# Decoder block with self-attention, cross-attention and gated feed-forward over four batches

A Trainium2 kernel in raw Bass, and a series of changes to it. Each change is traced through the code, then its result is given.

The kernel walks steps `s` from `FIRST` to `END`, each with eight slots, and every engine emits its own share of each step; 32 groups of four heads follow `ORDER`, self-attention (`s`) or cross-attention (`c`). TensorE computes scores into `s_bank`, turns probabilities through `t_bank` or an idle `m_bank`, accumulates values in `pv_bank`, and runs the projection and feed-forward jobs in `m_bank` slots that `plan()` assigns. ACT and DVE empty the banks, mostly as high and low parts for three-product matmuls, while Pool scales probabilities, finishes layer-norm factors and splits feed-forward weights. SP loads weights, inputs and `stack`, and carries the residual through `xres` and `x2`. Only counted semaphores order the engines, and `res2`, `f_xln` and `res1` are allocated over the released ring `cx`.

## The inputs

The reference program's inputs, by name, type and shape:

~~~text
x: float32 [4, 512, 512]
ctx_2048: float32 [4, 512, 512]
L0_attn_q_w: float32 [512, 512]
L0_attn_q_b: float32 [512]
L0_attn_k_w: float32 [512, 512]
L0_attn_k_b: float32 [512]
L0_attn_v_w: float32 [512, 512]
L0_attn_v_b: float32 [512]
L0_attn_o_w: float32 [512, 512]
L0_attn_o_b: float32 [512]
L0_ffn_W_up: float32 [512, 512]
L0_ffn_W_down: float32 [512, 512]
L0_ffn_W_gate: float32 [8, 512]
L0_ffn_W_expert: float32 [512, 512]
~~~

## The kernel

This version passes the check below. Parts that the changes do not touch are left out, as marked.

~~~python
from contextlib import ExitStack
import concourse.bass as bass
from concourse import mybir
ALU = mybir.AluOpType
ACT = mybir.ActivationFunctionType
F32 = mybir.dt.float32
F32R = mybir.dt.float32r
BF16 = mybir.dt.bfloat16
B, T, D, NH = 4, 512, 512, 16
HD = D // NH
PART = 128
NT = T // PART
KC = D // PART
PAIRS = NH // 2
NE = 8
SCALE = HD ** -0.5
EPS = 1e-5
MASKED = -1.0e38
BIG = 3.0e38
RS = 3 * HD
OFF = [PART * q * (q + 1) // 2 for q in range(NT + 1)]
T_ACT, T_DVE = (0, 1, 4, 5), (2, 3, 6, 7)
QL, QH, KH, KL = range(4)
def f32(ap):
    return ap.bitcast(F32)
def wait_alone(eng, sem, value, passed):
    eng.wait_ge(sem, value)
    eng.sem_inc(passed, 1)
def need(eng, sem, value):
    if value > 0:
        eng.wait_ge(sem, value)
NPS, NGS = B * PAIRS, B * KC
NP, NG = 2 * NPS, 2 * NGS
FIRST = -4
ORDER = "s" * 14 + "cscscc" + "c" * 12
IS_SELF = [k == "s" for k in ORDER]
RANK = [ORDER[:G].count(ORDER[G]) for G in range(NG)]
SELF_AT = [G for G in range(NG) if IS_SELF[G]]
CROSS_AT = [G for G in range(NG) if not IS_SELF[G]]
SELF_END = 2 * SELF_AT[-1] + 3
WQ, WK, WV, WO = range(4)
UP, EXPERT, DOWN, HID = WV, WQ, WK, WO
GSTEPS = NT + 5
GATE_AT, UP_AT, TURN_AT, EXP_AT, DOWN_AT, UNITS = 8, 12, 13, 28, 44, 60
RING = 6
L_PV = {KC * b - 3: b for b in range(1, B)}
NS, NTB = 3, 2
FEED = tuple(PAIRS * (PAIRS * (f + B + 1) + 2) + 4 + 4 * (f // 2) for f in range(B))
def own(G):
    return 0 <= G < NG and IS_SELF[G]
def other(G):
    return 0 <= G < NG and not IS_SELF[G]
def own_rank(P):
    return 2 * RANK[P // 2] + P % 2
def feed_start(f):
    return FEED[f]
def stats_slots(j):
    z = PAIRS * PAIRS * (j - 1)
    if j <= B:
        z -= 2 * PAIRS if j == B else 0
        return [z - 8, z - 7, z, z + 1]
    if j == B + 2:
        return [z + 24, z + 25, z + 28, z + 29]
    return [z + 17, z + 20, z + 24, z + 25] if j == B + 1 else [z - 7, z - 3, z + 1, z + 5]
def norm_slots(j):
    z = PAIRS * PAIRS * (j - 1)
    if j < B:
        return [z + 16, z + 17, z + 24, z + 25]
    if j == B:
        return [z + 2, z + 3, z + 5, z + 6]
    if j <= B + 2:
        return [z + 32, z + 33, z + 36, z + 37]
    return [z + 28, z + 29, z + 32, z + 33]
def f_stats_slots(f):
    z = PAIRS * (PAIRS * (f + B + 1) + 1)
    return [z + 1, z + 2, z + 4, z + 5]
def f_norm_slots(f):
    z = PAIRS * (PAIRS * (f + B + 1) + 2)
    return [z, z + 1, z + 2, z + 3]
END = (feed_start(B - 1) + UNITS) // PAIRS + 1
def plan():
    jobs = []
    def put(key, step, slot, slots, held=0):
        jobs.append((PAIRS * step + slot, slots, held, key))
    for n, G in enumerate(SELF_AT):
        put(("Q", n), 2 * G - 4, 4 if n and n % KC == 0 else 0, 4)
        put(("K", n), 2 * G - 3, 0, 4)
    for b in range(B):
        for t in range(NT):
            if b:
                put(("V", b, t), PAIRS * b - 3 + t, 4, 4)
                if t:
                    put(("L", b, t), PAIRS * b - 5, 4 + t + t // 3, 1)
            else:
                put(("V", b, t), t - 2, 4, 4)
            if b == B - 1:
                put(("O", b, t), SELF_END + t, 0, 4)
            elif b == B - 2:
                put(("O", b, t), (25, 28, 29, 31)[t], 4 * (t // 3), 4)
            else:
                put(("O", b, t), PAIRS * (b + 1) + 1 + t, 4 if t < 2 else 0, 4)
    for f in range(B):
        u = feed_start(f)
        put(("FG", f), 0, u + GATE_AT, 4, 3)
        for m in range(KC):
            if f < B - 1:
                put(("FL", f, m), 0, u + 1 + 2 * m, 1)
            put(("FU", f, m), 0, u + UP_AT + 4 * m, 4)
            put(("FE", f, m), 0, u + EXP_AT + 4 * m, 4)
            put(("FD", f, m), 0, u + DOWN_AT + 4 * m, 4)
    jobs.sort(key=lambda job: job[0])
    last, free = [None] * 2, [-10 ** 6] * 2
    bank_of, before, running, ended = {}, {}, {}, {}
    for z, slots, held, key in jobs:
        n = free.index(min(free))
        assert free[n] <= z
        bank_of[key], before[key] = n, last[n]
        last[n], free[n] = key, z + slots + held
        for part in range(slots):
            running.setdefault(z + part, []).append((key, part))
        ended.setdefault(z + slots, []).append(key)
    for b in range(1, B):
        z, key = PAIRS * (PAIRS * b - 5) + 4, ("L", b, 0)
        bank_of[key] = 2
        running.setdefault(z, []).append((key, 0))
        ended.setdefault(z + 1, []).append(key)
    for m in range(KC):
        key = ("FL", B - 1, m)
        bank_of[key] = 3 + m
        ended.setdefault(feed_start(B - 1) + 2 + m, []).append(key)
    spans = [sorted((z, z + slots + held, key) for z, slots, held, key in jobs if bank_of[key] == n) for n in range(2)]
    users = {n: [(z, end, key) for z, end, key in spans[n]] for n in range(2)}
    latest = {("t", n): None for n in range(NTB)}
    stamp = {("t", n): -10 ** 6 + n for n in range(NTB)}
    turn_bank, turn_before = {}, {}
    for P in range(NP):
        for i in range(PAIRS):
            z = PAIRS * P + i
            choice = [("t", n) for n in range(NTB)]
            for n in range(2):
                if z > PAIRS and all(end + 2 <= z or start >= z + 4 for start, end, key in users[n] if key[0] != "T"):
                    choice.append(("m", n))
            at = {c: max([start for start, end, key in users[c[1]] if start < z], default=-10 ** 6) if c[0] == "m" else stamp[c]
                  for c in choice}
            best = min(choice, key=lambda c: at[c])
            turn_bank[P, i] = best
            if best[0] == "t":
# ... lines 148 to 160 left out
BANK_OF, BEFORE, RUNNING, ENDED, TURN_BANK, TURN_BEFORE = plan()
def decoder_block(nc, dram):
# ... lines 163 to 165 left out
    with ExitStack() as ctx:
        def sb(name, shape, dt=F32):
            return ctx.enter_context(nc.sbuf_tensor(name, shape, dt))
        def sem(name):
            return ctx.enter_context(nc.semaphore(name))
        def bank(name):
            return ctx.enter_context(nc.psum_tensor(name, [PART, T], F32))
# ... lines 173 to 175 left out
        xT_hi = sb("xT_hi", [PART, KC, T], F32R)
        xT_lo = sb("xT_lo", [PART, KC, T], F32R)
        stage = sb("stage", [PART, 2, 4, T], F32R)
        stack = sb("stack", [PART, 2, 2, 2, T], F32R)
        V = [sb("V0", [PART, NT, D]), sb("V1", [PART, NT, D])]
        xln = V[0]
        probs = sb("probs", [PART, 3, OFF[NT]])
        prob = [sb(f"prob{kb}", [PART, 4, T - PART * kb]) for kb in range(NT)]
        xt = sb("xt", [PART, NT, D])
        xres = sb("xres", [PART, NT, D])
        kraw = sb("kraw", [PART, 2, T])
        cv = sb("cv", [PART, 2, NT, PART])
        cn = sb("cn", [PART, T])
        row = sb("row", [PART, T])
        o_bias, lg = row, row
        ident = sb("ident", [PART, PART])
        mask = sb("mask", [PART, T])
        neg_half = sb("neg_half", [PART, NT])
        bias = sb("bias", [PART, 3, KC])
        g_raw = sb("g_raw", [PART, KC, NE])
        g_hi = sb("g_hi", [PART, KC, PART], F32R)
        g_lo = sb("g_lo", [PART, KC, PART], F32R)
# ... lines 198 to 213 left out
        with nc.sbuf_tensor("cx", [PART, RING, 2, T], F32R) as cx:
            pass
        res2, f_xln, res1 = sb("res2", [PART, NT, D]), sb("f_xln", [PART, NT, D]), sb("res1", [PART, NT, D])
        RES = [xt, res1, res2, xres]
        raw = [probs.rearrange("p h n -> p (h n)")[:, 0:KC * D].rearrange("p (c n) -> p c n", c=KC),
               prob[0], xres, V[1]]
        f_raw = {UP: V[1], EXPERT: V[1], DOWN: V[1]}
        s_bank = [bank(f"s{i}") for i in range(NS)]
        t_bank = [bank(f"t{i}") for i in range(NTB)]
        pv_bank = bank("pv")
        m_bank = [bank("m0"), bank("m1")]
        first_bank = [*m_bank, pv_bank, t_bank[0]]
        x_loaded = [sem(f"x_loaded{t}") for t in range(NT)]
        w_loaded = [[sem(f"w_loaded{i}{c}") for c in range(KC)] for i in range(4)]
        w_hi_done = [sem(f"w_hi_done{i}") for i in range(4)]
        w_lo_done = [sem(f"w_lo_done{i}") for i in range(4)]
        wq_rest = sem("wq_rest")
        f_loaded = {UP: sem("up_loaded"), EXPERT: sem("expert_loaded"), DOWN: sem("down_loaded")}
        f_hi_done, f_lo_done = sem("f_hi_done"), sem("f_lo_done")
        small_in, made = sem("small_in"), sem("made")
        g_loaded, g_cleared, g_hi_done, g_lo_done = sem("g_loaded"), sem("g_cleared"), sem("g_hi_done"), sem("g_lo_done")
        res_loaded, res_biased = sem("res_loaded"), sem("res_biased")
        x2_stored = [sem(f"x2_stored{b}") for b in range(B - 1)]
        v_loaded, y_stored = [sem("v_loaded0"), sem("v_loaded1")], sem("y_stored")
# ... lines 238 to 258 left out
        def copied(P, i):
            if i in T_ACT:
                return t_act, len(T_ACT) * P + T_ACT.index(i) + 1
            return t_dve, len(T_DVE) * P + T_DVE.index(i) + 1
        def emptied(key):
            kind, n, m = key if len(key) == 3 else (*key, 0)
            if kind == "T":
                return copied(n, m)
            return {"L": (lnt_lo, KC * n + m + 1), "Q": (q_lo, SELF_AT[n] + 1 if kind == "Q" else 0), "K": (k_lo, n + 1), "V": (v_out, NT * n + m + 1),
                    "O": (o_out, NT * n + m + 1), "FL": (fl_lo, KC * n + m + 1),
                    "FG": (gate_out, n + 1), "FU": (h_lo_done, KC * n + m + 1), "FE": (exp_out, NT * n + m + 1),
                    "FD": (y_done, NT * n + m + 1)}[kind]
        def score_tile(P, i):
            return s_bank[(PAIRS * P + i) % NS][:, 0:PART * (i % NT + 1)]
        def turned_tile(P, i):
            kind, n = TURN_BANK[P, i]
            return (t_bank if kind == "t" else m_bank)[n][:, 0:T - PART * (i % NT)]
        def out_bank(key):
            return [*m_bank, pv_bank, *s_bank, *t_bank][BANK_OF[key]]
        def chunk(c):
            return slice(PART * c, PART * c + PART)
        @block.sync
        def _(sp):
            def load_x(dst, src):
                for t in range(NT):
                    sp.dma_start(dst[:, t, :], src[:, t, :]).then_inc(x_loaded[t], 16)
            def load_stack(P):
                G = P // 2
                sp.wait_ge(q_lo, G + 1)
                sp.wait_ge(k_lo if IS_SELF[G] else ck_lo, RANK[G] + 1)
                for h in range(2):
                    need(sp, s_mm, PAIRS * (P - 2) + NT * (h + 1))
                    j = 2 * (P % 2) + h
                    src = stage[HD * j:HD * j + HD, G % 2]
                    for r, pick in enumerate((slice(QH, KH + 1), slice(QH, KL + 1, 2), slice(QL, KH + 1, 2))):
                        sp.dma_start(f32(stack[HD * r:HD * r + HD, P % 2, h, :, :]), f32(src[:, pick, :]))\
                            .then_inc(stack_in[P % 2][h], 16)
            def load_kraw(G):
                n = RANK[G]
                need(sp, ck_lo, n - 1)
                sp.dma_start(kraw[:, n % 2, :], ctx_k[n // KC, :, n % KC, :]).then_inc(kraw_in[n % 2], 16)
            def load_values(G):
                n = RANK[G]
                if n >= 2:
                    sp.wait_ge(pv_done, NT * (CROSS_AT[n - 2] + 1))
                sp.dma_start(cv[:, n % 2, :, :], ctx_v[n // KC][:, :, chunk(n % KC)]).then_inc(v_loaded[n % 2], 16)
            def load_weight(name, slot):
                sp.dma_start(f_raw[slot][:, :, :], dram[name].rearrange("(c p) n -> p c n", p=PART))\
                    .then_inc(f_loaded[slot], 16)
            load_x(xt, x_in[0])
            for i in (WQ, WK):
# ... lines 310 to 318 left out
            for s in range(FIRST, END):
                if 0 <= s + 2 < NP:
                    load_stack(s + 2)
                b, p = divmod(s, PAIRS)
                if p == 4 and b + 2 < B:
                    sp.wait_ge(lnt_mm, KC * (b + 2))
                    load_x(xt, x_in[b + 2])
                if s == 1:
                    sp.wait_ge(w_lo_done[WV], KC)
                    sp.dma_start(xres[:, :, :], x_in[0]).then_inc(res_loaded, 16)
                for n in range(1, B):
                    first = PAIRS * n + 5 if n < B - 1 else NPS + 1
                    if s == first:
                        sp.wait_ge(o_out, NT * n)
                        sp.dma_start(x2[n - 1], xres[:, :, :]).then_inc(x2_stored[n - 1], 16)
                    if s == first + 1:
                        sp.wait_ge(x2_stored[n - 1], 16)
                        sp.dma_start(xres[:, :, :], x_in[n]).then_inc(res_loaded, 16)
                if s == 20:
                    sp.wait_ge(lnt_mm, KC * B)
                    load_x(xt, x2[0])
                if s == 32:
                    sp.wait_ge(o_mm, NT * 3)
                    sp.wait_ge(x2_stored[1], 16)
                    load_x(res1, x2[1])
                if s % 2 == 0 and other(s // 2 + 3):
                    load_kraw(s // 2 + 3)
                if s % 2 == 1 and other((s + 1) // 2):
                    load_values((s + 1) // 2)
                if s == SELF_END:
                    sp.wait_ge(pv_done, NT * (SELF_AT[-1] + 1))
                    load_weight("upT", UP)
                if s == SELF_END + 3:
                    sp.wait_ge(f_lo_done, KC)
                    load_weight("expert", EXPERT)
                if s == SELF_END + 4:
                    sp.wait_ge(o_mm, NT * B)
                    sp.wait_ge(x2_stored[2], 16)
                    load_x(res2, x2[2])
                if s == SELF_END + 6:
                    sp.wait_ge(f_lo_done, 2 * KC)
                    load_weight("downT", DOWN)
                for f in range(B - 1):
                    if s == (feed_start(f) + UNITS) // PAIRS + 1:
                        sp.wait_ge(y_done, NT * (f + 1))
                        sp.dma_start(out[f], RES[f][:, :, :]).then_inc(y_stored, 16)
            for t in range(NT):
                sp.wait_ge(y_done, NT * (B - 1) + t + 1)
                sp.dma_start(out[B - 1][:, t, :], RES[B - 1][:, t, :]).then_inc(y_stored, 16)
            sp.wait_ge(y_stored, 16 * (B - 1 + NT))
        @block.tensor
        def _(pe):
            def scores(P, i):
                h, qb = divmod(i, NT)
                if qb == 0:
                    pe.wait_ge(stack_in[P % 2][h], 48 * (P // 2 + 1))
                need(pe, s_max, PAIRS * P + i - NS + 1)
                N = PART * (qb + 1)
                nc.tensor.matmul(score_tile(P, i), stack[0:RS, P % 2, h, 0, chunk(qb)],
                                 stack[0:RS, P % 2, h, 1, 0:N], start=True, stop=True).then_inc(s_mm, 1)
            def turn(P, i):
                h, kb = divmod(i, NT)
                if kb == 0:
                    if own(P // 2):
                        pe.wait_ge(p_done, PAIRS * own_rank(P) + NT * (h + 1))
                    else:
                        pe.wait_ge(p_exp, PAIRS * P + NT * (h + 1))
                if TURN_BEFORE[P, i] is not None:
                    pe.wait_ge(*emptied(TURN_BEFORE[P, i]))
                dst = turned_tile(P, i)
                for qb in range(kb, NT):
                    mm = nc.tensor.transpose(dst[:, chunk(qb - kb)],
                                             probs[:, (2 * P + h) % 3, OFF[qb] + PART * kb:OFF[qb] + PART * kb + PART],
                                             ident[:, :])
                mm.then_inc(t_mm, 1)
            def left(G):
                if IS_SELF[G]:
                    pe.wait_ge(cx_lo_done, RANK[G] + 1)
                else:
                    pe.wait_ge(c_mul, RANK[G] + 1)
            def values(G, kb):
                n = RANK[G]
                if kb == 0:
                    if G == 0:
                        pe.wait_ge(lnt_lo, KC)
                    if G in L_PV:
                        pe.wait_ge(lnt_lo, KC * L_PV[G] + 1)
                    if G > 0:
                        left(G - 1)
                    if other(G + 2):
                        pe.wait_ge(q_lo, G + 3)
                    if not IS_SELF[G]:
                        pe.wait_ge(v_loaded[n % 2], 16 * (n // 2 + 1))
                if IS_SELF[G]:
                    pe.wait_ge(v_out, NT * (n // KC) + kb + 1)
                    v = V[n // KC % 2][:, kb, chunk(n % KC)]
                else:
                    v = cv[:, n % 2, kb, :]
                pe.wait_ge(*copied(2 * G + 1, NT + kb))
                for j in range(4):
                    mm = nc.tensor.matmul(pv_bank[HD * j:HD * j + HD, PART * kb:T], v[:, HD * j:HD * j + HD],
                                          prob[kb][:, j, :], start=(kb == 0), stop=(kb == NT - 1))
                mm.then_inc(pv_done, 1)
            def three(dst, lhs, rhs, c):
                nc.tensor.matmul(dst, lhs[1], rhs[0], start=(c == 0), stop=False)
                nc.tensor.matmul(dst, lhs[0], rhs[1], start=False, stop=False)
                return nc.tensor.matmul(dst, lhs[0], rhs[0], start=False, stop=(c == KC - 1))
            def bank_for(key):
                if BANK_OF[key] == 2:
                    left(KC * key[1] - 4)
                elif BEFORE[key] is not None:
                    pe.wait_ge(*emptied(BEFORE[key]))
                else:
                    pe.wait_ge(lnt_lo, BANK_OF[key] + 1)
            def turn_x(dst, src, c):
                for t in range(NT):
                    mm = nc.tensor.transpose(dst[:, chunk(t)], src[:, t, chunk(c)], ident[:, :])
                return mm
            def fill(key, c):
# ... lines 438 to 442 left out
                if kind == "L":
                    if m == 0:
                        pe.wait_ge(ln_done, NT * (n + 1))
                    turn_x(dst, xt, m).then_inc(lnt_mm, 1)
                elif kind in ("Q", "K"):
                    w = WQ if kind == "Q" else WK
# ... lines 449 to 456 left out
                    if c == KC - 1:
                        mm.then_inc(q_mm if kind == "Q" else k_mm, 1)
                elif kind == "V":
                    if n == 0 and m == 0:
                        pe.wait_ge(w_lo_done[WV], c + 1)
                    mm = three(dst, (xT_hi[:, c, chunk(m)], xT_lo[:, c, chunk(m)]), (w_hi[:, WV, c, :], w_lo[:, WV, c, :]), c)
                    if c == KC - 1:
                        mm.then_inc(v_mm, 1)
                elif kind == "O":
                    if n == 0 and m == 0:
# ... lines 467 to 471 left out
                    if c == KC - 1:
                        mm.then_inc(o_mm, 1)
                elif kind == "FL":
                    if m == 0:
                        pe.wait_ge(f_ln, NT * (n + 1))
                    turn_x(dst, f_xln, m).then_inc(fl_mm, 1)
                elif kind == "FG":
                    pe.wait_ge(fl_lo, KC * n + c + 1)
# ... lines 480 to 482 left out
                    if c == KC - 1:
                        mm.then_inc(gate_mm, 1)
                elif kind == "FU":
                    if n == 0 and m == 0:
                        pe.wait_ge(f_lo_done, c + 1)
                    mm = three(dst, (w_hi[:, UP, c, chunk(m)], w_lo[:, UP, c, chunk(m)]), (xT_hi[:, c, :], xT_lo[:, c, :]), c)
                    if c == KC - 1:
                        mm.then_inc(up_mm, 1)
                elif kind == "FE":
                    if n == 0 and m == 0:
                        pe.wait_ge(f_lo_done, KC + c + 1)
                    mm = three(dst, (xT_hi[:, c, chunk(m)], xT_lo[:, c, chunk(m)]),
                               (w_hi[:, EXPERT, c, :], w_lo[:, EXPERT, c, :]), c)
                    if c == KC - 1:
                        mm.then_inc(exp_mm, 1)
                elif kind == "FD":
                    if n == 0 and m == 0:
                        pe.wait_ge(f_lo_done, 2 * KC + c + 1)
                    if m == 0:
                        pe.wait_ge(h_lo_done, KC * n + c + 1)
                    mm = three(dst, (h_hi[:, c, chunk(m)], h_lo[:, c, chunk(m)]), (w_hi[:, DOWN, c, :], w_lo[:, DOWN, c, :]), c)
                    if c == KC - 1:
                        mm.then_inc(down_mm, 1)
            def queries(G):
                n = RANK[G]
                left(G - 3)
                if n % KC == 0:
                    pe.wait_ge(ln_done, NT * (B + n // KC + 1))
                turn_x(pv_bank, xln, n % KC).then_inc(q_mm, 1)
            def back(G):
                pe.wait_ge(cn_done, RANK[G] + 1)
                for t in range(NT):
                    mm = nc.tensor.transpose(pv_bank[:, chunk(t)], cn[:, chunk(t)], ident[:, :])
                mm.then_inc(c_mm, 1)
            def turn_last():
                f = B - 1
                for t in range(NT):
                    pe.wait_ge(f_ln, NT * f + t + 1)
                    for m in range(KC):
                        dst = out_bank(("FL", f, m))
                        mm = nc.tensor.transpose(dst[:, chunk(t)], f_xln[:, t, chunk(m)], ident[:, :])
                        if t == NT - 1:
                            mm.then_inc(fl_mm, 1)
            def turn_gate(f):
                pe.wait_ge(lg_done, f + 1)
                dst = out_bank(("FG", f))
                for t in range(NT):
                    mm = nc.tensor.transpose(dst[:, chunk(t)], lg[:, chunk(t)], ident[:, :])
                mm.then_inc(gate_t, 1)
            pe.wait_ge(made, 5)
            for t in range(NT):
                pe.wait_ge(ln_done, t + 1)
                for c in range(KC):
                    mm = nc.tensor.transpose(first_bank[c][:, chunk(t)], xt[:, t, chunk(c)], ident[:, :])
                    if t == NT - 1:
                        mm.then_inc(lnt_mm, 1)
            for s in range(FIRST, END):
                for i in range(PAIRS):
                    z = PAIRS * s + i
                    if 0 <= s + 1 < NP:
                        scores(s + 1, i)
                    for key, part in RUNNING.get(z, ()):
                        fill(key, part)
                    if s % 2 == 0 and 0 <= s // 2 - 1 < NG and i == 0:
                        for kb in range(NT):
                            values(s // 2 - 1, kb)
                    if 0 <= s < NP:
                        turn(s, i)
                    if z == feed_start(B - 1) + 1:
                        turn_last()
                    for f in range(B):
                        if z == feed_start(f) + TURN_AT:
                            turn_gate(f)
                    if s % 2 == 1 and other((s + 3) // 2) and i == 1:
                        queries((s + 3) // 2)
                    if s % 2 == 0 and other(s // 2 - 1) and i == (4 if s < NP else 3):
                        back(s // 2 - 1)
        @block.vector
        def _(dve):
            def top_of(P, i):
                h, qb = divmod(i, NT)
                N = PART * (qb + 1)
                dve.wait_ge(s_mm, PAIRS * P + i + 1)
                nc.vector.tensor_tensor_reduce(probs[:, (2 * P + h) % 3, OFF[qb]:OFF[qb + 1]], score_tile(P, i),
                                               mask[:, T - N:T], -SCALE, BIG, ALU.add, ALU.min,
                                               negmax[:, P % 2, h, qb:qb + 1]).then_inc(s_max, 1)
            def turned(P, i):
                h, kb = divmod(i, NT)
                dve.wait_ge(t_mm, PAIRS * P + i + 1)
                if P % 2 == 0:
                    need(dve, pv_done, NT * (P // 2 - 1) + kb + 1)
                nc.vector.tensor_copy(prob[kb][:, 2 * (P % 2) + h, :], turned_tile(P, i)).then_inc(t_dve, 1)
            def recip(P, h):
                dve.wait_ge(p_exp, PAIRS * P + NT * (h + 1))
                nc.vector.reciprocal(rsum[:, P % 2, h, :], rowsum[:, P % 2, h, :]).then_inc(r_done, 1)
            def c_recip(G):
                dve.wait_ge(p_exp, PAIRS * 2 * (G + 1))
                nc.vector.reciprocal(c_rsum[:, G % 2, :, :], c_rowsum[:, G % 3, :, :]).then_inc(cr_done, 1)
            def ln_stats(j, t):
                if j == 2 * B - 1:
                    dve.wait_ge(o_out, NT * B)
                else:
                    dve.wait_ge(x_loaded[t], 16 * (j + 1))
                src = xt if j < B else RES[j - B]
                nc.vector.bn_stats(stats[:, t, :], src[:, t, :]).then_inc(ln_stat, 1)
                dve.wait_ge(ln_stat, NT * j + t + 1)
                nc.vector.bn_aggr(mv[:, t, :], stats[:, t, :]).then_inc(ln_mv, 1)
            def f_stats_of(f, t):
                if t == 0:
                    dve.wait_ge(c_out, KC * (f + 1))
                nc.vector.bn_stats(f_stats[:, t, :], RES[f][:, t, :]).then_inc(f_stat, 1)
                dve.wait_ge(f_stat, NT * f + t + 1)
                nc.vector.bn_aggr(f_mv[:, t, :], f_stats[:, t, :]).then_inc(f_mv_done, 1)
            def split_lo(i, c):
                dve.wait_ge(w_hi_done[i], c + 1)
                nc.vector.tensor_tensor(w_lo[:, i, c, :], raw[i][:, c, :], f32(w_hi[:, i, c, :]), ALU.subtract)\
                    .then_inc(w_lo_done[i], 1)
            def ln_norm(j, t):
                if t == 0:
                    dve.wait_ge(ln_rstd, j + 1)
                    if j == B:
                        dve.wait_ge(pv_done, NT * KC * (B - 1))
                    if j > B:
                        dve.wait_ge(q_mm, CROSS_AT[KC * (j - B) - 1] + 1)
                src = xt if j < B else RES[j - B]
                dst = xt if j < B else xln
                nc.vector.tensor_scalar(dst[:, t, :], src[:, t, :], mv[:, t, 0:1], rstd[:, t:t + 1], ALU.subtract, ALU.mult)\
                    .then_inc(ln_done, 1)
            def f_norm(f, t):
                if t == 0:
                    dve.wait_ge(f_rstd_done, f + 1)
                    if f == 0:
                        dve.wait_ge(o_mm, NT * B)
                nc.vector.tensor_scalar(f_xln[:, t, :], RES[f][:, t, :], f_mv[:, t, 0:1], f_rstd[:, t:t + 1],
                                        ALU.subtract, ALU.mult).then_inc(f_ln, 1)
            def first_lo(c):
                dve.wait_ge(lnt_hi, c + 1)
                nc.vector.tensor_tensor(xT_lo[:, c, :], first_bank[c][:, :], f32(xT_hi[:, c, :]), ALU.subtract)\
                    .then_inc(lnt_lo, 1)
            def context_lo(G):
                n = RANK[G]
                dve.wait_ge(cx_hi_done, n + 1)
                part = cx[:, n % RING]
                nc.vector.scalar_tensor_tensor(out=part[:, 1, :], in0=pv_bank[:, :], scalar=bias[:, 2, n % KC:n % KC + 1],
                                               in1=f32(part[:, 0, :]), op0=ALU.add, op1=ALU.subtract).then_inc(cx_lo_done, 1)
            def empty(key):
# ... lines 629 to 635 left out
                elif kind in ("Q", "K"):
                    w, hi, lo = (WQ, QH, QL) if kind == "Q" else (WK, KH, KL)
                    G = SELF_AT[n]
# ... lines 639 to 646 left out
                elif kind == "O":
                    dve.wait_ge(res_biased, NT * n + m + 1)
                    dve.wait_ge(o_mm, NT * n + m + 1)
                    nc.vector.tensor_tensor(xres[:, m, :], src[:, :], xres[:, m, :], ALU.add).then_inc(o_out, 1)
                elif kind == "FU":
                    dve.wait_ge(h_hi_done, KC * n + m + 1)
# ... lines 653 to 666 left out
            def query_lo(G):
                dve.wait_ge(q_hi, G + 1)
                nc.vector.tensor_tensor(stage[:, G % 2, QL, :], pv_bank[:, :], f32(stage[:, G % 2, QH, :]), ALU.subtract)\
                    .then_inc(q_lo, 1)
            def back_scaled(G):
                n = RANK[G]
                dve.wait_ge(c_mm, n + 1)
                dve.wait_ge(cr_done, n + 1)
                nc.vector.tensor_tensor(cn[:, :].rearrange("p (t j d) -> p t j d", t=NT, j=4),
                                        pv_bank[:, :].rearrange("p (t j d) -> p t j d", t=NT, j=4),
                                        c_rsum[:, G % 2, :, :].unsqueeze(3).broadcast_to([PART, NT, 4, HD]),
                                        ALU.mult).then_inc(c_mul, 1)
# ... lines 679 to 715 left out
            for s in range(FIRST, END):
                b, p = divmod(s, PAIRS)
                for i in range(PAIRS):
# ... lines 719 to 730 left out
                    for key in ENDED.get(z, ()):
                        if key[0] not in ("V", "FG", "Q", "K"):
                            empty(key)
                    if s % 2 == 0 and own(s // 2 - 1) and i == 4:
                        context_lo(s // 2 - 1)
                    if s % 2 == 1 and other((s + 3) // 2) and i == 5:
                        query_lo((s + 3) // 2)
                    if s % 2 == 0 and other(s // 2 - 1) and i == 1:
                        c_recip(s // 2 - 1)
                    if s % 2 == 0 and other(s // 2 - 1) and i == (5 if s < NP else 4):
                        back_scaled(s // 2 - 1)
                    for j in range(1, 2 * B):
                        if z in stats_slots(j):
                            ln_stats(j, stats_slots(j).index(z))
                        if z in norm_slots(j):
                            ln_norm(j, norm_slots(j).index(z))
                    for f in range(B):
                        if z in f_stats_slots(f):
                            f_stats_of(f, f_stats_slots(f).index(z))
                        if z in f_norm_slots(f):
                            f_norm(f, f_norm_slots(f).index(z))
                        route(f, z - feed_start(f))
        @block.scalar
        def _(act):
            def exped(P, i):
                h, qb = divmod(i, NT)
                act.wait_ge(s_max, PAIRS * P + i + 1)
                tile = probs[:, (2 * P + h) % 3, OFF[qb]:OFF[qb + 1]]
                j = 2 * (P % 2) + h
                total = rowsum[:, P % 2, h, qb:qb + 1] if own(P // 2) else c_rowsum[:, P // 2 % 3, qb, j:j + 1]
                nc.scalar.activation(tile, tile, ACT.Exp, bias=negmax[:, P % 2, h, qb:qb + 1], scale=-1.0,
                                     accum_out=total).then_inc(p_exp, 1)
            def turned(P, i):
                h, kb = divmod(i, NT)
                act.wait_ge(t_mm, PAIRS * P + i + 1)
                if P % 2 == 0 and h == 0:
                    need(act, pv_done, NT * (P // 2 - 1) + kb + 1)
                nc.scalar.activation(prob[kb][:, 2 * (P % 2) + h, :], turned_tile(P, i), ACT.Copy).then_inc(t_act, 1)
            def split_hi(i, c):
                act.wait_ge(w_loaded[i][c], 16)
                nc.scalar.activation(w_hi[:, i, c, :], raw[i][:, c, :], ACT.Copy).then_inc(w_hi_done[i], 1)
            def context_hi(G):
                n = RANK[G]
                act.wait_ge(pv_done, NT * (G + 1))
                if IS_SELF[G]:
                    if n >= RING:
                        act.wait_ge(o_mm, NT * ((n - RING) // KC + 1))
                    nc.scalar.activation(cx[:, n % RING, 0, :], pv_bank[:, :], ACT.Identity,
                                         bias=bias[:, 2, n % KC:n % KC + 1]).then_inc(cx_hi_done, 1)
                else:
                    need(act, c_out, n)
                    nc.scalar.activation(cn[:, :], pv_bank[:, :], ACT.Copy).then_inc(cn_done, 1)
            def empty(key):
                kind, n = key[0], key[1]
                m = key[2] if len(key) == 3 else 0
                src = out_bank(key)[:, :]
                if kind in ("L", "FL"):
                    act.wait_ge(lnt_mm if kind == "L" else fl_mm, KC * n + m + 1)
                    nc.scalar.activation(xT_hi[:, m, :], src, ACT.Copy).then_inc(lnt_hi if kind == "L" else fl_hi, 1)
                elif kind in ("Q", "K"):
                    w, hi = (WQ, QH) if kind == "Q" else (WK, KH)
                    G = SELF_AT[n]
# ... lines 793 to 812 left out
            def query_hi(G):
                act.wait_ge(q_mm, G + 1)
                act.wait_ge(stack_in[1][1], 48 * (G - 1))
                nc.scalar.activation(stage[:, G % 2, QH, :], pv_bank[:, :], ACT.Copy).then_inc(q_hi, 1)
            for c in range(KC):
                split_hi(WQ, c)
# ... lines 819 to 855 left out
        def _(pool):
            def scaled(P, h, qb):
                if qb == 0:
                    pool.wait_ge(r_done, 2 * own_rank(P) + h + 1)
                tile = probs[:, (2 * P + h) % 3, OFF[qb]:OFF[qb + 1]]
                nc.gpsimd.tensor_scalar(tile, tile, rsum[:, P % 2, h, qb:qb + 1], 0.0, ALU.mult, ALU.add).then_inc(p_done, 1)
            def ln_scale(j):
                pool.wait_ge(ln_mv, NT * (j + 1))
                nc.gpsimd.tensor_scalar(veps[:, :], mv[:, :, 1], EPS, None, ALU.add).then_inc(ln_eps, 1)
                pool.wait_ge(ln_eps, j + 1)
                nc.gpsimd.tensor_tensor(rstd[:, :], veps[:, :], neg_half[:, 0:NT], ALU.pow).then_inc(ln_rstd, 1)
            def f_scale(f):
                pool.wait_ge(f_mv_done, NT * (f + 1))
                nc.gpsimd.tensor_scalar(f_veps[:, :], f_mv[:, :, 1], EPS, None, ALU.add).then_inc(f_eps, 1)
                pool.wait_ge(f_eps, f + 1)
                nc.gpsimd.tensor_tensor(f_rstd[:, :], f_veps[:, :], neg_half[:, 0:NT], ALU.pow).then_inc(f_rstd_done, 1)
            def biased(b, t):
                if t == 0:
                    pool.wait_ge(res_loaded, 16 * (b + 1))
                nc.gpsimd.tensor_tensor(xres[:, t, :], xres[:, t, :], o_bias[:, :], ALU.add).then_inc(res_biased, 1)
            def keys(G):
                n = RANK[G]
                pool.wait_ge(kraw_in[n % 2], 16 * (n // 2 + 1))
                for i in range(2):
                    for h in range(2):
                        pool.wait_ge(stack_in[i][h], 48 * (G - 1))
                nc.gpsimd.tensor_copy(stage[:, G % 2, KH, :], kraw[:, n % 2, :]).then_inc(ck_hi, 1)
                pool.wait_ge(ck_hi, n + 1)
                nc.gpsimd.tensor_tensor(stage[:, G % 2, KL, :], kraw[:, n % 2, :], f32(stage[:, G % 2, KH, :]),
                                        ALU.subtract).then_inc(ck_lo, 1)
            def added(G):
                n = RANK[G]
                pool.wait_ge(c_mul, n + 1)
                part = RES[n // KC][:, :, chunk(n % KC)]
                nc.gpsimd.tensor_tensor(part, cn[:, :].rearrange("p (t n) -> p t n", t=NT), part, ALU.add).then_inc(c_out, 1)
            def split_lo(i, c, done):
                pool.wait_ge(w_hi_done[i], c + 1)
                nc.gpsimd.tensor_tensor(w_lo[:, i, c, :], raw[i][:, c, :], f32(w_hi[:, i, c, :]), ALU.subtract)\
                    .then_inc(done, 1)
            def f_split(n, slot, c):
                if c == 0:
                    pool.wait_ge(f_loaded[slot], 16)
                    if slot == EXPERT:
                        pool.wait_ge(q_mm, SELF_AT[-1] + 1)
                    else:
                        pool.wait_ge(v_mm if slot == UP else k_mm, NGS)
                nc.gpsimd.tensor_copy(w_hi[:, slot, c, :], f_raw[slot][:, c, :]).then_inc(f_hi_done, 1)
                pool.wait_ge(f_hi_done, KC * n + c + 1)
                nc.gpsimd.tensor_tensor(w_lo[:, slot, c, :], f_raw[slot][:, c, :], f32(w_hi[:, slot, c, :]), ALU.subtract)\
                    .then_inc(f_lo_done, 1)
            nc.gpsimd.memset(neg_half[:, :], -0.5).then_inc(made, 1)
            nc.gpsimd.memset(ident[:, :], 0.0).then_inc(made, 1)
            nc.gpsimd.memset(mask[:, :], 0.0).then_inc(made, 1)
            pool.wait_ge(made, 3)
# ... lines 910 to 923 left out
            for s in range(FIRST, END):
                b, p = divmod(s, PAIRS)
                if own(s // 2):
                    for qb in range(NT):
                        scaled(s, 1, qb)
                if s % 2 == 1 and other((s - 3) // 2):
                    added((s - 3) // 2)
                if s % 2 == 0 and other(s // 2 + 2):
                    keys(s // 2 + 2)
                for j in range(1, 2 * B):
                    if s == stats_slots(j)[-1] // PAIRS + (j not in (B + 1, B + 2)):
                        ln_scale(j)
                for f in range(B):
                    if s == f_stats_slots(f)[-1] // PAIRS:
                        f_scale(f)
                if 3 <= s < 3 + NT:
                    biased(0, s - 3)
                for t in range(NT):
                    if PAIRS * 2 - 1 <= s - t < NPS - 1 and (s - t) % PAIRS == 7:
                        biased((s - t) // PAIRS, t)
                    if s == NPS + 3 + t // 2:
                        biased(B - 1, t)
                if s == NPS - 8:
                    nc.gpsimd.memset(f32(g_hi[:, :, :]), 0.0).then_inc(g_cleared, 1)
                if s == NPS - 7:
                    nc.gpsimd.memset(f32(g_lo[:, :, :]), 0.0).then_inc(g_cleared, 1)
                if s == NPS:
                    pool.wait_ge(g_hi_done, 1)
                    nc.gpsimd.tensor_tensor(g_lo[:, :, 0:NE], g_raw[:, :, :], f32(g_hi[:, :, 0:NE]), ALU.subtract)\
                        .then_inc(g_lo_done, 1)
                for n, slot in enumerate((UP, EXPERT, DOWN)):
                    for c in range(KC):
                        if s == SELF_END + 1 + ((0, 1, 1, 1), (4, 4, 5, 5), (7, 7, 8, 8))[n][c]:
                            f_split(n, slot, c)
                if own((s + 1) // 2):
                    for qb in range(NT):
                        scaled(s + 1, 0, qb)
def kernel(**inputs):
    import numpy as _np
    import concourse.bacc as _bacc
    from concourse.bass_utils import run_bass_kernel_spmd as _run
    nc = _bacc.Bacc("TRN2", target_bir_lowering=False, num_devices=1, dynamic_dma_scratch_size=512)
    a = {k: _np.asarray(v) for k, v in inputs.items()}
    rows = B * T
    def column(v):
        return v.reshape(KC, PART).T
    laid = {
        "x": a["x"].reshape(rows, D),
# ... lines 972 to 980 left out
    dram = {k: nc.dram_tensor(f"in_{k}", list(v.shape), F32, kind="ExternalInput").ap() for k, v in laid.items()}
    dram["x2"] = nc.dram_tensor("x2", [rows, D], F32, kind="Internal").ap()
    dram["out"] = nc.dram_tensor("out", [rows, D], F32, kind="ExternalOutput").ap()
# ... lines 984 to 987 left out
~~~

## The check

Each version is built for the chip and then run in the instruction-level simulator with its race detector on. The run must end, and the outputs must be finite and agree with the reference within bounds. A version can fail by a data race (a PSUM bank conflict among them), a semaphore race, a deadlock, NaN or inf, wrong values, a read of memory that it has not written, or a refusal by the build. The simulator fills memory that was never written with NaN and refuses most reads of bytes that still belong to an earlier tile.

## Change 1, to the kernel above

~~~diff
--- before.py
+++ after.py
@@ -68,8 +68,6 @@
         return [z + 16, z + 17, z + 24, z + 25]
     if j == B:
         return [z + 2, z + 3, z + 5, z + 6]
-    if j <= B + 2:
-        return [z + 32, z + 33, z + 36, z + 37]
     return [z + 28, z + 29, z + 32, z + 33]
 def f_stats_slots(f):
     z = PAIRS * (PAIRS * (f + B + 1) + 1)
@@ -94,9 +92,9 @@
             else:
                 put(("V", b, t), t - 2, 4, 4)
             if b == B - 1:
-                put(("O", b, t), SELF_END + t, 0, 4)
+                put(("O", b, t), SELF_END + min(t, 2), 4 * (t // 3), 4)
             elif b == B - 2:
-                put(("O", b, t), (25, 28, 29, 31)[t], 4 * (t // 3), 4)
+                put(("O", b, t), (25, 28, 29, 29)[t], 4 * (t // 3), 4)
             else:
                 put(("O", b, t), PAIRS * (b + 1) + 1 + t, 4 if t < 2 else 0, 4)
     for f in range(B):
~~~

The change moves the last `O` job of each of the last two batches to an earlier step in `plan()` and starts `norm_slots` for `j` of `B + 1` and `B + 2` four slots sooner. Two things are to be checked: whether every `O` job finds its bank in `m_bank` free and emptied, and whether all four `ln_stats` of each `j` precede the `ln_norm` that waits on `ln_rstd`.

With the new entries the `O` jobs of batch 2 start at slots 200, 224, 232 and 236, and those of batch 3 at 296, 304, 312 and 316, four slots each. Between 224 and 320 the only other `put` jobs are `Q` at 240 and `K` at 248. The job at 236 takes the bank whose last `put` job ended at 228, the job at 316 the one left at 308. `assert free[n] <= z` holds and `bank_for` still waits on `emptied(BEFORE[key])`, so the banks are in order.

For `j` of 5 the statistics end at slot 281 and the norms begin at 284. For `j` of 6 the statistics sit at 344, 345, 348 and 349, the norms now at 348, 349, 352 and 353. In slot 348 DVE emits `ln_stats(6, 2)`, then `ln_norm(6, 0)`, which waits for `ln_rstd` of 7.

That increment comes from `ln_scale(6)` on Pool, which waits for `ln_mv` of 28. Only 27 are issued; the 28th belongs to `ln_stats(6, 3)` in slot 349, behind the wait. DVE waits for Pool, Pool for DVE, and every later `s_max` is lost.

Verdict: it deadlocks.

Result: the version deadlocked.

~~~text
DeadlockException: Deadlock detected!
simulate(): machine quiescent with 18 timeline(s) still parked — deadlock:
  core 0 I-10585: parked on DeviceAcquire { device: Engine { engine: Activation, component: WAIT_STAGE }, role: OTHER, parts: DeviceParts { mask: 65535, mode: 0 } }
  core 0 I-10585: parked on SemWait { wait: SyncWait { sync_type: semaphore, id: 175, ant_name: Some("s_max"), wait_mode: sem_ge_imm, wait_value: Some(358), wait_reg: None }, receive_overhead_ns: 8 }
  core 0 I-10587: parked on DeviceAcquire { device: Engine { engine: Activation, component: WAIT_STAGE }, role: OTHER, parts: DeviceParts { mask: 65535, mode: 0 } }
  core 0 I-10589: parked on DeviceAcquire { device: Engine { engine: Activation, component: WAIT_STAGE }, role: OTHER, parts: DeviceParts { mask: 65535, mode: 0 } }
[cut]
~~~

## Change 2, to the kernel above

~~~diff
--- before.py
+++ after.py
@@ -61,14 +61,14 @@
         return [z - 8, z - 7, z, z + 1]
     if j == B + 2:
         return [z + 24, z + 25, z + 28, z + 29]
-    return [z + 17, z + 20, z + 24, z + 25] if j == B + 1 else [z - 7, z - 3, z + 1, z + 5]
+    return [z + 1, z + 5, z + 9, z + 13] if j == B + 1 else [z - 7, z - 3, z + 1, z + 5]
 def norm_slots(j):
     z = PAIRS * PAIRS * (j - 1)
     if j < B:
         return [z + 16, z + 17, z + 24, z + 25]
     if j == B:
         return [z + 2, z + 3, z + 5, z + 6]
-    if j <= B + 2:
+    if j == B + 2:
         return [z + 32, z + 33, z + 36, z + 37]
     return [z + 28, z + 29, z + 32, z + 33]
 def f_stats_slots(f):
@@ -94,9 +94,9 @@
             else:
                 put(("V", b, t), t - 2, 4, 4)
             if b == B - 1:
-                put(("O", b, t), SELF_END + t, 0, 4)
+                put(("O", b, t), SELF_END + min(t, 2), 4 * (t // 3), 4)
             elif b == B - 2:
-                put(("O", b, t), (25, 28, 29, 31)[t], 4 * (t // 3), 4)
+                put(("O", b, t), (25, 28, 29, 29)[t], 4 * (t // 3), 4)
             else:
                 put(("O", b, t), PAIRS * (b + 1) + 1 + t, 4 if t < 2 else 0, 4)
     for f in range(B):
@@ -326,18 +326,16 @@
                 if s == 1:
                     sp.wait_ge(w_lo_done[WV], KC)
                     sp.dma_start(xres[:, :, :], x_in[0]).then_inc(res_loaded, 16)
-                for n in range(1, B):
-                    first = PAIRS * n + 5 if n < B - 1 else NPS + 1
-                    if s == first:
-                        sp.wait_ge(o_out, NT * n)
-                        sp.dma_start(x2[n - 1], xres[:, :, :]).then_inc(x2_stored[n - 1], 16)
-                    if s == first + 1:
-                        sp.wait_ge(x2_stored[n - 1], 16)
-                        sp.dma_start(xres[:, :, :], x_in[n]).then_inc(res_loaded, 16)
+                if p == 5 + b // 3 and 1 <= b < B:
+                    sp.wait_ge(o_out, NT * b)
+                    sp.dma_start(x2[b - 1], xres[:, :, :]).then_inc(x2_stored[b - 1], 16)
+                if p == 6 + b // 3 and 1 <= b < B:
+                    sp.wait_ge(x2_stored[b - 1], 16)
+                    sp.dma_start(xres[:, :, :], x_in[b]).then_inc(res_loaded, 16)
                 if s == 20:
                     sp.wait_ge(lnt_mm, KC * B)
                     load_x(xt, x2[0])
-                if s == 32:
+                if s == 30:
                     sp.wait_ge(o_mm, NT * 3)
                     sp.wait_ge(x2_stored[1], 16)
                     load_x(res1, x2[1])
@@ -351,7 +349,6 @@
                 if s == SELF_END + 3:
                     sp.wait_ge(f_lo_done, KC)
                     load_weight("expert", EXPERT)
-                if s == SELF_END + 4:
                     sp.wait_ge(o_mm, NT * B)
                     sp.wait_ge(x2_stored[2], 16)
                     load_x(res2, x2[2])
@@ -931,7 +928,7 @@
                 if s % 2 == 0 and other(s // 2 + 2):
                     keys(s // 2 + 2)
                 for j in range(1, 2 * B):
-                    if s == stats_slots(j)[-1] // PAIRS + (j not in (B + 1, B + 2)):
+                    if s == stats_slots(j)[-1] // PAIRS + (j != B + 2):
                         ln_scale(j)
                 for f in range(B):
                     if s == f_stats_slots(f)[-1] // PAIRS:
@@ -941,7 +938,7 @@
                 for t in range(NT):
                     if PAIRS * 2 - 1 <= s - t < NPS - 1 and (s - t) % PAIRS == 7:
                         biased((s - t) // PAIRS, t)
-                    if s == NPS + 3 + t // 2:
+                    if s == NPS + t // 2:
                         biased(B - 1, t)
                 if s == NPS - 8:
                     nc.gpsimd.memset(f32(g_hi[:, :, :]), 0.0).then_inc(g_cleared, 1)
~~~

The change runs the last `O` job of each of the last two batches, the third `x2` store, the last `xres` reload and the statistics of `res1` earlier. Two things are to be checked: whether `res1` is loaded only after the `O` matmuls have read the `cx` slots beneath it, and whether `xres` is reloaded only after `o_out` and `x2_stored[2]` cover its previous contents.

Each of the six `cx` slots holds 4096 bytes per partition, and `res2`, `f_xln` and `res1` take 8192 each, so `res1` lies on ring slots 4 and 5. Their users are self ranks 4, 5, 10 and 11, in batches 1 and 2; ranks end at 15. SP loads `res1` at `s == 30` after `sp.wait_ge(o_mm, NT * 3)`, and the twelfth `o_mm` comes from the job in slots 236 to 239. The Trainium skill, page "TensorE: Matmul & The Clock Gate", says matmuls complete in program order, so 12 covers every `O` read of batches 0 to 2. DVE's read in `context_lo(11)` is covered by `left(11)` in `values(12, 0)`, step 26.

For `b` of 3 the new conditions give the store at `s` of 30 and the reload at 31. The store waits for `o_out` of 12, the last add of batch 2; the reload waits for `x2_stored[2]` of 16. The stacks for pairs 30 and 31 were issued at `s` of 28 and 29, so slot 240 is reachable. `biased(3, 0)` then waits for the fourth `res_loaded`, 64. Both buffers are free when written.

Verdict: it passes the check.

Result: the version passed the check.

## Change 3, on top of change 2

~~~diff
--- before.py
+++ after.py
@@ -45,7 +45,7 @@
 RING = 6
 L_PV = {KC * b - 3: b for b in range(1, B)}
 NS, NTB = 3, 2
-FEED = tuple(PAIRS * (PAIRS * (f + B + 1) + 2) + 4 + 4 * (f // 2) for f in range(B))
+FEED = tuple(PAIRS * (PAIRS * (f + B + 1) + 2) + 4 for f in range(B))
 def own(G):
     return 0 <= G < NG and IS_SELF[G]
 def other(G):
@@ -60,7 +60,7 @@
         z -= 2 * PAIRS if j == B else 0
         return [z - 8, z - 7, z, z + 1]
     if j == B + 2:
-        return [z + 24, z + 25, z + 28, z + 29]
+        return [z + 14, z + 15, z + 20, z + 21]
     return [z + 1, z + 5, z + 9, z + 13] if j == B + 1 else [z - 7, z - 3, z + 1, z + 5]
 def norm_slots(j):
     z = PAIRS * PAIRS * (j - 1)
@@ -68,8 +68,6 @@
         return [z + 16, z + 17, z + 24, z + 25]
     if j == B:
         return [z + 2, z + 3, z + 5, z + 6]
-    if j == B + 2:
-        return [z + 32, z + 33, z + 36, z + 37]
     return [z + 28, z + 29, z + 32, z + 33]
 def f_stats_slots(f):
     z = PAIRS * (PAIRS * (f + B + 1) + 1)
@@ -103,8 +101,7 @@
         u = feed_start(f)
         put(("FG", f), 0, u + GATE_AT, 4, 3)
         for m in range(KC):
-            if f < B - 1:
-                put(("FL", f, m), 0, u + 1 + 2 * m, 1)
+            put(("FL", f, m), 0, u + 1 + 2 * m, 1)
             put(("FU", f, m), 0, u + UP_AT + 4 * m, 4)
             put(("FE", f, m), 0, u + EXP_AT + 4 * m, 4)
             put(("FD", f, m), 0, u + DOWN_AT + 4 * m, 4)
@@ -124,10 +121,6 @@
         bank_of[key] = 2
         running.setdefault(z, []).append((key, 0))
         ended.setdefault(z + 1, []).append(key)
-    for m in range(KC):
-        key = ("FL", B - 1, m)
-        bank_of[key] = 3 + m
-        ended.setdefault(feed_start(B - 1) + 2 + m, []).append(key)
     spans = [sorted((z, z + slots + held, key) for z, slots, held, key in jobs if bank_of[key] == n) for n in range(2)]
     users = {n: [(z, end, key) for z, end, key in spans[n]] for n in range(2)}
     latest = {("t", n): None for n in range(NTB)}
@@ -217,7 +210,7 @@
         RES = [xt, res1, res2, xres]
         raw = [probs.rearrange("p h n -> p (h n)")[:, 0:KC * D].rearrange("p (c n) -> p c n", c=KC),
                prob[0], xres, V[1]]
-        f_raw = {UP: V[1], EXPERT: V[1], DOWN: V[1]}
+        f_raw = {UP: f_xln, EXPERT: V[1], DOWN: V[1]}
         s_bank = [bank(f"s{i}") for i in range(NS)]
         t_bank = [bank(f"t{i}") for i in range(NTB)]
         pv_bank = bank("pv")
@@ -274,7 +267,7 @@
             kind, n = TURN_BANK[P, i]
             return (t_bank if kind == "t" else m_bank)[n][:, 0:T - PART * (i % NT)]
         def out_bank(key):
-            return [*m_bank, pv_bank, *s_bank, *t_bank][BANK_OF[key]]
+            return [*m_bank, pv_bank][BANK_OF[key]]
         def chunk(c):
             return slice(PART * c, PART * c + PART)
         @block.sync
@@ -345,15 +338,14 @@
                     load_values((s + 1) // 2)
                 if s == SELF_END:
                     sp.wait_ge(pv_done, NT * (SELF_AT[-1] + 1))
+                    load_weight("expert", EXPERT)
+                if s == SELF_END + 3:
+                    sp.wait_ge(o_mm, NT * B)
                     load_weight("upT", UP)
+                    sp.wait_ge(x2_stored[2], 16)
+                    load_x(res2, x2[2])
                 if s == SELF_END + 3:
                     sp.wait_ge(f_lo_done, KC)
-                    load_weight("expert", EXPERT)
-                    sp.wait_ge(o_mm, NT * B)
-                    sp.wait_ge(x2_stored[2], 16)
-                    load_x(res2, x2[2])
-                if s == SELF_END + 6:
-                    sp.wait_ge(f_lo_done, 2 * KC)
                     load_weight("downT", DOWN)
                 for f in range(B - 1):
                     if s == (feed_start(f) + UNITS) // PAIRS + 1:
@@ -545,14 +537,12 @@
                             values(s // 2 - 1, kb)
                     if 0 <= s < NP:
                         turn(s, i)
-                    if z == feed_start(B - 1) + 1:
-                        turn_last()
                     for f in range(B):
                         if z == feed_start(f) + TURN_AT:
                             turn_gate(f)
                     if s % 2 == 1 and other((s + 3) // 2) and i == 1:
                         queries((s + 3) // 2)
-                    if s % 2 == 0 and other(s // 2 - 1) and i == (4 if s < NP else 3):
+                    if s % 2 == 0 and other(s // 2 - 1) and i == 4:
                         back(s // 2 - 1)
         @block.vector
         def _(dve):
@@ -609,7 +599,7 @@
                 if t == 0:
                     dve.wait_ge(f_rstd_done, f + 1)
                     if f == 0:
-                        dve.wait_ge(o_mm, NT * B)
+                        dve.wait_ge(f_lo_done, 2 * KC)
                 nc.vector.tensor_scalar(f_xln[:, t, :], RES[f][:, t, :], f_mv[:, t, 0:1], f_rstd[:, t:t + 1],
                                         ALU.subtract, ALU.mult).then_inc(f_ln, 1)
             def first_lo(c):
@@ -734,7 +724,7 @@
                         query_lo((s + 3) // 2)
                     if s % 2 == 0 and other(s // 2 - 1) and i == 1:
                         c_recip(s // 2 - 1)
-                    if s % 2 == 0 and other(s // 2 - 1) and i == (5 if s < NP else 4):
+                    if s % 2 == 0 and other(s // 2 - 1) and i == 5:
                         back_scaled(s // 2 - 1)
                     for j in range(1, 2 * B):
                         if z in stats_slots(j):
@@ -928,7 +918,7 @@
                 if s % 2 == 0 and other(s // 2 + 2):
                     keys(s // 2 + 2)
                 for j in range(1, 2 * B):
-                    if s == stats_slots(j)[-1] // PAIRS + (j != B + 2):
+                    if s == stats_slots(j)[-1] // PAIRS + 1:
                         ln_scale(j)
                 for f in range(B):
                     if s == f_stats_slots(f)[-1] // PAIRS:
@@ -948,9 +938,9 @@
                     pool.wait_ge(g_hi_done, 1)
                     nc.gpsimd.tensor_tensor(g_lo[:, :, 0:NE], g_raw[:, :, :], f32(g_hi[:, :, 0:NE]), ALU.subtract)\
                         .then_inc(g_lo_done, 1)
-                for n, slot in enumerate((UP, EXPERT, DOWN)):
+                for n, slot in enumerate((EXPERT, UP, DOWN)):
                     for c in range(KC):
-                        if s == SELF_END + 1 + ((0, 1, 1, 1), (4, 4, 5, 5), (7, 7, 8, 8))[n][c]:
+                        if s == SELF_END + 1 + ((0, 1, 1, 1), (3, 3, 4, 4), (5, 5, 6, 6))[n][c]:
                             f_split(n, slot, c)
                 if own((s + 1) // 2):
                     for qb in range(NT):
~~~

The change splits `EXPERT` before `UP`, stages `upT` in `f_xln`, and turns the last batch's `FL` tiles through the ordinary banks on an evenly spaced feed. Two things are to be checked: whether `FU`, with its `f_lo_done` threshold as printed, reads `w_hi` and `w_lo` only after the `UP` split, and whether `f_xln` is free of `cx` readers when `upT` lands and split before `f_norm` writes.

Pool now splits in the order `EXPERT`, `UP`, `DOWN`, so `f_lo_done` values 1 to 4 belong to `EXPERT` and 5 to 8 to `UP`. `FU` waits for `c + 1`, at most 4, which covers `EXPERT` alone. On DVE, however, `f_norm(0, 0)` waits for `2 * KC`, 8, before the first `f_ln`. TensorE waits for `f_ln` of 4 in the first `FL` job at slot 341, and `FU` starts at slot 352 on the same queue. That chain carries the `UP` split to `FU`. `FE` waits for 5 to 8, above the 1 to 4 it needs.

`f_xln` lies on ring slots 2 and 3, last used by ranks 14 and 15. `upT` is issued at `s` of 40 after `o_mm` of 16, whose last job runs in slots 316 to 319. Before that, at step 38, `values(18, 0)` calls `left(17)` and waits for `cx_lo_done` of 16, so DVE's reads are over too. The splits read `f_xln` after `f_loaded[UP]`, and `f_lo_done` of 8 ends those reads before `f_norm` writes at slot 336. `f_scale(0)`, ahead of them on Pool, needs only statistics through slot 333.

Verdict: it passes the check.

Result: the version passed the check.
